# Reordering of the per-batch step across PE, ACT and DVE: attention, projections, quantised layer, PSUM bank assignment, and half-granular row maxima

A Trainium2 kernel in raw Bass, reviewed for correctness before it was run.

## The reference

~~~python
import numpy as np
import jax
import jax.numpy as jnp
def _softmax(x, axis=-1):
    return jax.nn.softmax(x, axis=axis)
def _gelu(x):
    return jax.nn.gelu(x, approximate=True)
def _silu(x):
    return jax.nn.silu(x)
def _sigmoid(x):
    return jax.nn.sigmoid(x)
def _layernorm(x, axis=-1, eps=1e-05):
    m = jnp.mean(x, axis=axis, keepdims=True)
    v = jnp.var(x, axis=axis, keepdims=True)
    return (x - m) / jnp.sqrt(v + eps)
def _scatter_add(tgt, idx, src, axis=0):
    return tgt.at[idx].add(src)
def _segment_sum(src, seg, n):
    return jax.ops.segment_sum(src, seg, n)
kernel_name = 'mk_flamingo_gated_d1_seqx_r2_e99735'
def setup_inputs(seed: int=0):
    np.random.seed(seed)
    _w = jnp.asarray
    def _rec_inputs():
        import jax
        import jax.numpy as jnp
        _rk = jax.random.key(seed)
        x = 7.22e-05 + 1 * jax.random.normal(jax.random.fold_in(_rk, 1), (16, 512, 512), jnp.float32)
        _lenS = 512 - jax.random.randint(jax.random.fold_in(_rk, 7), (16,), 0, max(1, 512 // 4) + 1, jnp.int32)
        _lenS2 = 120 - jax.random.randint(jax.random.fold_in(_rk, 8), (16,), 0, max(1, 120 // 4) + 1, jnp.int32)
        _ctx_768P = jax.random.normal(jax.random.fold_in(_rk, 11), (16, 16, 384), jnp.float32)
        _ctx_768c = jax.random.dirichlet(jax.random.fold_in(_rk, 511), 0.3 * jnp.ones((16,), jnp.float32), (16, 120))
        _ctx_768t = jnp.einsum('bsk,bkd->bsd', _ctx_768c, _ctx_768P)
        _ctx_768t = _ctx_768t * jax.lax.rsqrt(jnp.mean(jnp.square(_ctx_768t)) + 1e-12) * 0.953939
        ctx_768 = -0.000191848 + 0.999787 * (_ctx_768t + 0.3 * jax.random.normal(jax.random.fold_in(_rk, 611), (16, 120, 384), jnp.float32))
        _g = jax.random.normal(jax.random.fold_in(_rk, 9001), (2, 1), jnp.float32)
        _g = jnp.sign(_g) * jnp.maximum(jnp.abs(_g), 1.0) + (_g == 0) * 1.0
        g_xattn = _g[0]
        g_ffn = _g[1]
        return (x, ctx_768, g_xattn, g_ffn)
    x, ctx_768, g_xattn, g_ffn = _rec_inputs()
    def _L0_xattn_setup():
        import math
        import jax, jax.numpy as jnp
        import numpy as np
        B, SQ, SKV = (4, 1024, 1024)
        D_EMBED, D_CROSS, D_ATT, N_HEADS = (512, 384, 512, 16)
        D_HEAD = D_ATT // N_HEADS
        def _split_heads(t):
            b, s, _ = t.shape
            return t.reshape(b, s, N_HEADS, D_HEAD).transpose(0, 2, 1, 3)
        key = jax.random.key(seed)
        ks = jax.random.split(key, 10)
        s_e = 1.0 / math.sqrt(D_EMBED)
        s_c = 1.0 / math.sqrt(D_CROSS)
        s_a = 1.0 / math.sqrt(D_ATT)
        return {'x': jax.random.normal(ks[0], (B, SQ, D_EMBED), jnp.float32), 'y': jax.random.normal(ks[1], (B, SKV, D_CROSS), jnp.float32), 'Wq': jax.random.normal(ks[2], (D_EMBED, D_ATT), jnp.float32) * s_e, 'bq': jax.random.normal(ks[3], (D_ATT,), jnp.float32) * 0.01, 'Wk': jax.random.normal(ks[4], (D_CROSS, D_ATT), jnp.float32) * s_c, 'bk': jax.random.normal(ks[5], (D_ATT,), jnp.float32) * 0.01, 'Wv': jax.random.normal(ks[6], (D_CROSS, D_ATT), jnp.float32) * s_c, 'bv': jax.random.normal(ks[7], (D_ATT,), jnp.float32) * 0.01, 'Wo': jax.random.normal(ks[8], (D_ATT, D_EMBED), jnp.float32) * s_a, 'bo': jax.random.normal(ks[9], (D_EMBED,), jnp.float32) * 0.01}
    _L0_xattn_all = _L0_xattn_setup()
    _L0_xattn_in = {k: v for k, v in _L0_xattn_all.items() if k in ('Wq', 'bq', 'Wk', 'bk', 'Wv', 'bv', 'Wo', 'bo')}
    del _L0_xattn_all
    def _L0_ffn_setup():
        import jax, jax.numpy as jnp
        import numpy as np
        B, S, IN, OUT = (4, 4096, 512, 512)
        EPS = 1e-06
        def _xla_quantized_matmul(x2d, weight_q, weight_scale):
            amax = jnp.max(jnp.abs(x2d), axis=-1, keepdims=True)
            x_scale = jnp.maximum(amax, EPS) / 127.0
            x_q = jnp.clip(jnp.round(x2d / x_scale), -128, 127).astype(jnp.int8)
            acc = jax.lax.dot_general(x_q, weight_q, (((1,), (1,)), ((), ())), preferred_element_type=jnp.int32)
            return acc.astype(jnp.float32) * x_scale * weight_scale[None, :]
        key = jax.random.key(seed)
        k1, k2, k3, k4 = jax.random.split(key, 4)
        x = jax.random.normal(k1, (B, S, IN), dtype=jnp.float32)
        weight_q = jax.random.randint(k2, (OUT, IN), -128, 128, dtype=jnp.int32).astype(jnp.int8)
        weight_scale = jax.random.uniform(k3, (OUT,), dtype=jnp.float32, minval=0.001, maxval=0.01)
        bias = jax.random.normal(k4, (OUT,), dtype=jnp.float32) * 0.01
        return {'x': x, 'weight_q': weight_q, 'weight_scale': weight_scale, 'bias': bias}
    _L0_ffn_all = _L0_ffn_setup()
    _L0_ffn_in = {k: v for k, v in _L0_ffn_all.items() if k in ('weight_q', 'weight_scale', 'bias')}
    del _L0_ffn_all
    return {'x': x, 'ctx_768': ctx_768, 'g_xattn': g_xattn, 'g_ffn': g_ffn, 'L0_xattn_Wq': _L0_xattn_in['Wq'], 'L0_xattn_bq': _L0_xattn_in['bq'], 'L0_xattn_Wk': _L0_xattn_in['Wk'], 'L0_xattn_bk': _L0_xattn_in['bk'], 'L0_xattn_Wv': _L0_xattn_in['Wv'], 'L0_xattn_bv': _L0_xattn_in['bv'], 'L0_xattn_Wo': _L0_xattn_in['Wo'], 'L0_xattn_bo': _L0_xattn_in['bo'], 'L0_ffn_weight_q': _L0_ffn_in['weight_q'], 'L0_ffn_weight_scale': _L0_ffn_in['weight_scale'], 'L0_ffn_bias': _L0_ffn_in['bias']}
def reference(x, ctx_768, g_xattn, g_ffn, L0_xattn_Wq, L0_xattn_bq, L0_xattn_Wk, L0_xattn_bk, L0_xattn_Wv, L0_xattn_bv, L0_xattn_Wo, L0_xattn_bo, L0_ffn_weight_q, L0_ffn_weight_scale, L0_ffn_bias):
    import jax
    import jax.numpy as jnp
    def _L0_xattn_ref(x, y, Wq, bq, Wk, bk, Wv, bv, Wo, bo):
        import math
        import jax, jax.numpy as jnp
        import numpy as np
        B, SQ, SKV = (4, 1024, 1024)
        D_EMBED, D_CROSS, D_ATT, N_HEADS = (512, 384, 512, 16)
        D_HEAD = D_ATT // N_HEADS
        def _split_heads(t):
            b, s, _ = t.shape
            return t.reshape(b, s, N_HEADS, D_HEAD).transpose(0, 2, 1, 3)
        q = _split_heads(x @ Wq + bq)
        k = _split_heads(y @ Wk + bk)
        v = _split_heads(y @ Wv + bv)
        scale = 1.0 / math.sqrt(D_HEAD)
        scores = jnp.einsum('bhqd,bhkd->bhqk', q, k) * scale
        weights = jax.nn.softmax(scores, axis=-1)
        out = jnp.einsum('bhqk,bhkd->bhqd', weights, v)
        out = out.transpose(0, 2, 1, 3).reshape(x.shape[0], x.shape[1], D_ATT)
        return out @ Wo + bo
    def _L0_ffn_ref(x, weight_q, weight_scale, bias):
        import jax, jax.numpy as jnp
        import numpy as np
        B, S, IN, OUT = (4, 4096, 512, 512)
        EPS = 1e-06
        def _xla_quantized_matmul(x2d, weight_q, weight_scale):
            amax = jnp.max(jnp.abs(x2d), axis=-1, keepdims=True)
            x_scale = jnp.maximum(amax, EPS) / 127.0
            x_q = jnp.clip(jnp.round(x2d / x_scale), -128, 127).astype(jnp.int8)
            acc = jax.lax.dot_general(x_q, weight_q, (((1,), (1,)), ((), ())), preferred_element_type=jnp.int32)
            return acc.astype(jnp.float32) * x_scale * weight_scale[None, :]
        orig_shape = x.shape
        x2d = x.reshape(-1, orig_shape[-1])
        out = _xla_quantized_matmul(x2d, weight_q, weight_scale)
        out = out.reshape(*orig_shape[:-1], out.shape[-1])
        out = out + bias
        return out
    x = x + jnp.tanh(g_xattn[0]) * _L0_xattn_ref(_layernorm(x, axis=-1), ctx_768, L0_xattn_Wq, L0_xattn_bq, L0_xattn_Wk, L0_xattn_bk, L0_xattn_Wv, L0_xattn_bv, L0_xattn_Wo, L0_xattn_bo)
    x = x + jnp.tanh(g_ffn[0]) * _L0_ffn_ref(_layernorm(x, axis=-1), L0_ffn_weight_q, L0_ffn_weight_scale, L0_ffn_bias)
    return x
_drawn_inputs = setup_inputs
def setup_inputs(seed=0):
    import zlib
    import numpy as np
    out = dict(_drawn_inputs(seed))
    spreads = {}
    factors = {'L0_xattn_bq': 32.355,
     'L0_xattn_bk': 64.0,
     'L0_xattn_bv': 5.778,
     'L0_xattn_bo': 5.496,
     'L0_ffn_bias': 61.7}
    for name, (base, spread) in spreads.items():
        noise = np.random.default_rng([zlib.crc32(name.encode()), seed]).standard_normal(out[name].shape)
        drawn = base * np.exp(spread * noise) if base else spread * noise
        out[name] = jnp.asarray(drawn.astype(out[name].dtype))
    for name, factor in factors.items():
        out[name] = (out[name] * factor).astype(out[name].dtype)
    return out
~~~

## The kernel before

This version passed the check below.

Parts that the change does not touch are left out, as marked.

~~~python
from contextlib import ExitStack
import numpy as np
import concourse.bass as bass
from concourse import mybir
ALU = mybir.AluOpType
ACT = mybir.ActivationFunctionType
AX = mybir.AxisListType
F32 = mybir.dt.float32
F32R = mybir.dt.float32r
BF16 = mybir.dt.bfloat16
I8 = mybir.dt.int8
I32 = mybir.dt.int32
P = 128
HEADS = 16
DH = 32
ROWG = P // DH
BANK = 512
LN_EPS = 1e-5
Q_EPS = 1e-6
Q_MAX = 127.0
MAGIC = 1.5 * 2.0 ** 23
class Batch:
    def __init__(self, half, parity):
        self.half, self.parity = half, parity
    def nth(self, per, k=0):
        return self.half * (2 * per) + (self.parity * per + k + 1)
    def after(self):
        return Batch(self.half + self.parity, 1 - self.parity)
    def before(self):
        return Batch(self.half - (1 - self.parity), 1 - self.parity)
def wait_apart(engine, semaphore, value, carrier):
    engine.wait_ge(semaphore, value)
    engine.sem_inc(carrier, 1)
def gated_layer(nc, x, ctx_t, consts_f32, consts_bf16, g_xattn, g_ffn, wq, bq, wk, bk, wv, bv, wo, bo,
                wq8, w_scale, w_bias, out):
    B, S, D = x.shape
    PAIRS, _, CT, KEYS2 = ctx_t.shape
    KEYS = KEYS2 // 2
    QT = S // P
    DT = D // P
    SCALE = float(DH) ** -0.5
# ... lines 42 to 44 left out
    with ExitStack() as ctx:
        def sb(name, shape, dt=F32):
            return ctx.enter_context(nc.sbuf_tensor(name, shape, dt))
        def ps(name, shape, dt=F32):
            return ctx.enter_context(nc.psum_tensor(name, shape, dt))
        def sem(name):
            return ctx.enter_context(nc.semaphore(name))
# ... lines 52 to 125 left out
        xb_ready = sem("xb_ready")
        proj_done, x1_ready = sem("proj_done"), sem("x1_ready")
        x1_stats, x1_mean, x1_neg = sem("x1_stats"), sem("x1_mean"), sem("x1_neg")
        x1_pool = sem("x1_pool")
# ... lines 130 to 139 left out
        FIRST, LAST = Batch(0, 0), Batch(PAIRS - 1, 1)
        SECOND, THIRD = FIRST.after(), FIRST.after().after()
        LAST2, LAST3 = LAST.before(), LAST.before().before()
        LOOPS = PAIRS - 2
        wq_stage = probs[:].rearrange("p r s -> p (r s)")
        wo_stage = x1[:].rearrange("p t n -> p (t n)")
        w8_stage = on[0][:].bitcast(I8)
        CONSTS = 13
        PER_Q, PER_K = 12, 12
        QUADS = [slice(r * DH, (r + 1) * DH) for r in range(ROWG)]
        def keys_of(b):
            return slice(b.parity * KEYS, (b.parity + 1) * KEYS)
        @block.sync
        def _(sp):
            def load_x(b, t):
                sp.dma_start(x_in[b.parity][:, t], x_v[b.half * 2 + b.parity, t]).then_inc(x_landed[b.parity][t], 16)
            def store(b, t):
                sp.wait_ge(out_ready, b.nth(QT, t))
                sp.dma_start(out_v[b.half * 2 + b.parity, t], x1[:, t]).then_inc(out_stored[t], 16)
            def load_ctx(pair):
                sp.dma_start(ctx_sb[:], ctx_t[pair]).then_inc(ctx_landed, 16)
            def stack_q(n, g):
                sp.wait_ge(q_split, n.nth(DT, 2 * g + 1))
                for r in range(ROWG):
                    heads = slice(2 * g * ROWG + r, 2 * (g + 1) * ROWG, ROWG)
                    for rows, part in ((QUADS[0], q_hi), (QUADS[1], q_lo), (QUADS[2], q_hi)):
                        sp.dma_start(q_stack[rows, heads].bitcast(F32),
                                     part[QUADS[r]].bitcast(F32)).then_inc(q_stacked[g], 16)
            def stack_k(n):
                for r in range(ROWG):
                    for rows, part in ((QUADS[0], k_hi), (QUADS[1], k_hi), (QUADS[2], k_lo)):
                        sp.dma_start(k_stack[rows, r::ROWG].bitcast(F32),
                                     part[QUADS[r], :, keys_of(n)].bitcast(F32)).then_inc(k_stacked, 16)
            def stack_max(n):
                sp.wait_ge(max_copied, n.nth(1))
                for part in range(2):
                    row = 3 * DH + part
                    sp.dma_start(q_stack[row:row + 1].bitcast(F32),
                                 neg_max_t[part * HEADS:(part + 1) * HEADS].bitcast(F32)).then_inc(max_stacked, 16)
            def const(dst, src):
# ... lines 180 to 206 left out
            stack_max(FIRST)
            def step(i, n, f, tail=True, pair_of_n=None, new_pair=None):
                last = i.before()
                def next_x(t):
                    if f:
# ... lines 212 to 224 left out
                if n:
                    sp.wait_ge(s_done, i.nth(DT, 3))
                    if pair_of_n is not None:
                        sp.wait_ge(k_split, pair_of_n * DT + DT)
                    stack_k(n)
                next_x(3)
                if n:
                    stack_q(n, 1)
                if new_pair is not None:
                    sp.wait_ge(v_done, n.nth(1))
                    load_ctx(new_pair)
# ... lines 236 to 253 left out
        def _(pe):
            PASSES = 3
            def three(out_ap, stat, mov, first=True, last=True):
                for p, (a, b) in enumerate(((0, 0), (0, 1), (1, 0))):
                    ins = pe.matmul(out_ap, stat[a], mov[b], start=first and p == 0, stop=last and p == PASSES - 1)
                return ins
            def turn_x(n, t, bank):
                pe.wait_ge(xn_ready, n.nth(QT, t))
                for c in range(DT):
                    ins = pe.transpose(bank[:, c * P:(c + 1) * P], xn[t % 2][:, c * P:(c + 1) * P], ident_f[:])
                ins.then_inc(x_turned, 1)
            def project_q(n, j, bank, tiles=range(DT)):
                cols = slice(j * P, (j + 1) * P)
                for c in tiles:
                    ins = three(bank[:], (wq_hi[:, c, cols], wq_lo[:, c, cols]), (xt_hi[:, c], xt_lo[:, c]),
                                c == 0, c == DT - 1)
                if tiles[-1] == DT - 1:
                    ins.then_inc(q_done, 1)
            def project_k(j, bank):
                for c in range(CT):
                    ins = pe.matmul(bank[:, 0:KEYS2], wk_sb[:, c, j * P:(j + 1) * P], ctx_sb[:, c],
                                    start=c == 0, stop=c == CT - 1)
                ins.then_inc(k_done, 1)
            def project_v(n, bank):
                for c in range(CT):
                    ins = pe.matmul(bank[0:KEYS, :], ctx_sb[:, c, keys_of(n)], wv_sb[:, c],
                                    start=c == 0, stop=c == CT - 1)
                ins.then_inc(v_done, 1)
            def scores_by_query(n, j):
                pe.wait_ge(q_stacked[j // 2], n.nth(1) * (16 * PER_Q))
                if j > 0:
                    pe.wait_ge(max_done, n.nth(DT, j - 1))
                else:
                    pe.wait_ge(k_stacked, n.nth(1) * (16 * PER_K))
                for t in range(QT):
                    for r in range(ROWG):
                        h = j * ROWG + r
                        ins = pe.matmul(scores[:, r, t * KEYS:(t + 1) * KEYS], q_stack[0:3 * DH, h, t * P:(t + 1) * P],
                                        k_stack[0:3 * DH, h], start=True, stop=True)
                ins.then_inc(a_done, 1)
            def turn_max(n, bank):
                pe.wait_ge(max_split, n.nth(2, 1))
                for t in range(QT):
                    ins = pe.transpose(bank[0:2 * HEADS, t * P:(t + 1) * P],
                                       neg_max[:, t].rearrange("p a h -> p (a h)").bitcast(F32), ident_f[:])
                ins.then_inc(max_turned, 1)
            def scores_by_key(i, j):
                if j == 0:
                    pe.wait_ge(max_stacked, i.nth(1) * 32)
                else:
                    pe.wait_ge(p_ready, i.nth(DT, j - 1))
                for r in range(ROWG):
                    h = j * ROWG + r
                    ins = pe.matmul(scores[0:KEYS, r], k_stack[:, h], q_stack[:, h], start=True, stop=True)
                ins.then_inc(s_done, 1)
            def attend(i, j):
                pe.wait_ge(p_ready, i.nth(DT, j))
                if j > 0:
                    pe.wait_ge(o_copied, i.nth(DT, j - 1))
                    pe.wait_ge(log_done, i.nth(DT, j - 1))
                for r in range(ROWG):
                    g = slice(r * DH, (r + 1) * DH)
                    h = slice((j * ROWG + r) * DH, (j * ROWG + r + 1) * DH)
                    pe.matmul(pv_ps[g, :], v_sb[0:KEYS, h], probs[0:KEYS, r], start=True, stop=True)
                for r in range(ROWG):
                    g = slice(r * DH, (r + 1) * DH)
                    ins = pe.matmul(sum_ps[g, :], ones_f[0:KEYS, :], probs[0:KEYS, r], start=True, stop=True)
                ins.then_inc(pv_done, 1)
            def project_o(i, t, bank):
                toks = slice(t * P, (t + 1) * P)
                for c in range(DT):
                    ins = three(bank[:], (o_hi[:, c, toks], o_lo[:, c, toks]), (wo_hi[:, c], wo_lo[:, c]),
                                c == 0, c == DT - 1)
                ins.then_inc(proj_done, 1)
            def turn_z(i, t, bank):
                pe.wait_ge(z_ready, i.nth(QT, t))
                turned = bank[:, 0:D // 2].bitcast(BF16)
                for c in range(DT):
                    ins = pe.transpose(turned[:, c * P:(c + 1) * P], z_b[t % 2][:, c * P:(c + 1) * P], ident_b[:])
                ins.then_inc(z_turned, 1)
            def quantised_layer(i, t, bank):
                pe.wait_ge(zt_ready, i.nth(QT, t))
                for c in range(DT):
                    ins = pe.matmul(bank[:], zt[t % 2][:, c], w8_b[:, c], start=c == 0, stop=c == DT - 1)
                ins.then_inc(ffn_done, 1)
            def step(i, n, f, tail=True, new_pair=None):
                last = i.before() if tail else None
                scores_by_key(i, 0)
                if tail:
                    quantised_layer(last, 1, bank_a)
                if n:
                    pe.wait_ge(x_split, n.nth(QT, 3))
                    project_q(n, 0, bank_b)
                if tail:
                    pe.wait_ge(u_ready, last.nth(QT, 1))
                    turn_z(last, 2, bank_a)
                scores_by_key(i, 1)
                attend(i, 0)
                if tail:
                    quantised_layer(last, 2, bank_a)
                if n:
                    pe.wait_ge(q_split, n.nth(DT, 0))
                    project_q(n, 1, bank_b, range(DT // 2))
                scores_by_key(i, 2)
                attend(i, 1)
                if n:
                    project_q(n, 1, bank_b, range(DT // 2, DT))
                if tail:
                    pe.wait_ge(u_ready, last.nth(QT, 2))
                    turn_z(last, 3, bank_a)
                scores_by_key(i, 3)
                attend(i, 2)
                if tail:
                    quantised_layer(last, 3, bank_a)
                if n:
                    pe.wait_ge(q_split, n.nth(DT, 1))
                    project_q(n, 2, bank_b)
                attend(i, 3)
                if n:
                    if tail:
                        pe.wait_ge(u_ready, last.nth(QT, 3))
                    project_q(n, 3, bank_a)
                    pe.wait_ge(q_split, n.nth(DT, 2))
                    project_v(n, bank_b)
                pe.wait_ge(o_split, i.nth(DT, 3))
                project_o(i, 0, pv_ps)
                if n:
                    scores_by_query(n, 0)
                project_o(i, 1, sum_ps)
                if n:
                    scores_by_query(n, 1)
                    pe.wait_ge(q_split, n.nth(DT, 3))
                project_o(i, 2, bank_a)
                if n:
                    scores_by_query(n, 2)
                if f:
                    pe.wait_ge(x1_ready, i.nth(QT, 1))
                    turn_x(f, 0, sum_ps)
                if n:
                    pe.wait_ge(v_ready, n.nth(1))
                project_o(i, 3, bank_b)
                if n:
                    scores_by_query(n, 3)
                pe.wait_ge(x1_ready, i.nth(QT, 0))
                turn_z(i, 0, pv_ps)
                if f:
                    pe.wait_ge(x1_ready, i.nth(QT, 2))
                    turn_x(f, 1, bank_a)
                quantised_layer(i, 0, pv_ps)
                if f:
                    pe.wait_ge(x_split, f.nth(QT, 0))
                    turn_x(f, 2, sum_ps)
                pe.wait_ge(x1_ready, i.nth(QT, 3))
                turn_z(i, 1, bank_b)
                if n:
                    if f:
                        pe.wait_ge(x_split, f.nth(QT, 1))
                    turn_max(n, bank_a)
                if f:
                    pe.wait_ge(u_ready, i.nth(QT, 0))
                    turn_x(f, 3, pv_ps)
                if new_pair is not None:
                    pe.wait_ge(max_copied, n.nth(1))
                    pe.wait_ge(ctx_landed, new_pair * 16 + 16)
                    project_k(0, bank_a)
                    pe.wait_ge(zt_ready, i.nth(QT, 1))
                    project_k(1, bank_b)
                    pe.wait_ge(k_split, new_pair * DT + 1)
                    project_k(2, bank_a)
                    pe.wait_ge(k_split, new_pair * DT + 2)
                    project_k(3, bank_b)
                    pe.wait_ge(k_split, new_pair * DT + 4)
            pe.wait_ge(const_landed, 16 * CONSTS)
            turn_x(FIRST, 0, bank_b)
            turn_x(FIRST, 1, bank_a)
            pe.wait_ge(x_split, 1)
            turn_x(FIRST, 2, bank_b)
            pe.wait_ge(x_split, 2)
            turn_x(FIRST, 3, bank_a)
            pe.wait_ge(ctx_landed, 16)
            for j, bank in enumerate((bank_b, bank_a, bank_b, bank_a)):
                if j < 2:
                    pe.wait_ge(x_split, 3 + j)
                else:
                    pe.wait_ge(k_split, j - 1)
                project_k(j, bank)
            pe.wait_ge(w_lo_done, 1)
            pe.wait_ge(k_split, 3)
            project_q(FIRST, 0, bank_b)
            pe.wait_ge(k_split, 4)
            project_q(FIRST, 1, bank_a)
            pe.wait_ge(q_split, 1)
            project_q(FIRST, 2, bank_b)
            pe.wait_ge(q_split, 2)
            project_q(FIRST, 3, bank_a)
            pe.wait_ge(rows_ready, 1)
            scores_by_query(FIRST, 0)
            scores_by_query(FIRST, 1)
            pe.wait_ge(q_split, 3)
            project_v(FIRST, bank_b)
            scores_by_query(FIRST, 2)
            scores_by_query(FIRST, 3)
            pe.wait_ge(q_split, 4)
            turn_max(FIRST, bank_a)
            turn_x(SECOND, 0, pv_ps)
            turn_x(SECOND, 1, sum_ps)
            pe.wait_ge(x_split, QT + 1)
            turn_x(SECOND, 2, pv_ps)
            pe.wait_ge(x_split, QT + 2)
            turn_x(SECOND, 3, sum_ps)
            pe.wait_ge(v_ready, 1)
            pe.wait_ge(rows_ready, 2)
            pe.wait_ge(w_lo_done, 2)
# ... lines 467 to 475 left out
            step(LAST, None, None)
            quantised_layer(LAST, 1, bank_a)
            turn_z(LAST, 2, bank_b)
            pe.wait_ge(u_ready, LAST.nth(QT, 1))
            quantised_layer(LAST, 2, bank_a)
            turn_z(LAST, 3, bank_b)
            pe.wait_ge(u_ready, LAST.nth(QT, 2))
            quantised_layer(LAST, 3, bank_a)
        @block.scalar
        def _(act):
            def normalise(n, t):
                act.wait_ge(x_pool, n.nth(3 * QT, 3 * t + 2))
                act.activation(xn[t % 2][:], x_in[n.parity][:, t], ACT.Identity, scale=ln_rstd[:, t, 0:1],
                               bias=ln_shift[:, t:t + 1]).then_inc(xn_ready, 1)
            def high_x(n, t, bank):
                act.wait_ge(x_turned, n.nth(QT, t))
                act.activation(xt_hi[:, :, t * P:(t + 1) * P], bank[:].rearrange("p (c s) -> p c s", c=DT),
# ... lines 493 to 501 left out
            def copy_max(n, bank):
                act.wait_ge(max_turned, n.nth(1))
                act.activation(neg_max_t[:], bank[0:2 * HEADS], ACT.Copy).then_inc(max_copied, 1)
            def exponentials(i, j):
                act.wait_ge(s_done, i.nth(DT, j))
                if j > 0:
                    act.wait_ge(pv_done, i.nth(DT, j - 1))
                act.activation(probs[0:KEYS], scores[0:KEYS], ACT.Exp, scale=SCALE).then_inc(p_ready, 1)
            def log_sums(i, j):
                act.wait_ge(pv_done, i.nth(DT, j))
                if j > 0:
                    act.wait_ge(o_norm, i.nth(DT, j - 1))
                act.activation(inv_sum[:], sum_ps[:], ACT.Ln).then_inc(log_done, 1)
            def invert_sums(i, j):
                act.wait_ge(log_done, i.nth(DT, j))
                act.activation(inv_sum[:], inv_sum[:], ACT.Exp, scale=-1.0).then_inc(inv_ready, 1)
            def high_o(i, j):
                act.wait_ge(o_norm, i.nth(DT, j))
                act.activation(o_hi[:, j], on[j % 2][:], ACT.Copy).then_inc(o_hi_done, 1)
            def centre(i, t):
                act.wait_ge(x1_neg, i.nth(QT, t))
                if t >= 2:
                    act.wait_ge(z_ready, i.nth(QT, t - 2))
                act.activation(cen[t % 2][:], x1[:, t], ACT.Identity, bias=neg_mean[:, t:t + 1]).then_inc(cen_ready, 1)
            def integers(i, t):
                act.wait_ge(scaled, i.nth(QT, t))
                act.activation(z_b[t % 2][:], cen[t % 2][:], ACT.Copy, bias=-MAGIC).then_inc(z_ready, 1)
            def copy_zt(i, t, bank):
                act.wait_ge(z_turned, i.nth(QT, t))
                act.activation(zt[t % 2][:].rearrange("p c s -> p (c s)"), bank[:, 0:D // 2].bitcast(BF16),
                               ACT.Copy).then_inc(zt_ready, 1)
            def step(i, n, f, tail=True, new_pair=None):
                last = i.before() if tail else None
                exponentials(i, 0)
                if tail:
                    integers(last, 2)
                    centre(last, 3)
                if n:
                    high_q(n, 0, bank_b)
                if tail:
                    copy_zt(last, 2, bank_a)
                log_sums(i, 0)
                exponentials(i, 1)
                invert_sums(i, 0)
                high_o(i, 0)
                if tail:
                    integers(last, 3)
                log_sums(i, 1)
                exponentials(i, 2)
                if n:
                    high_q(n, 1, bank_b)
                invert_sums(i, 1)
                high_o(i, 1)
                if tail:
                    copy_zt(last, 3, bank_a)
                log_sums(i, 2)
                exponentials(i, 3)
                invert_sums(i, 2)
                high_o(i, 2)
                log_sums(i, 3)
                invert_sums(i, 3)
                high_o(i, 3)
                if n:
                    high_q(n, 2, bank_b)
                    high_q(n, 3, bank_a)
                if f:
                    normalise(f, 0)
                    normalise(f, 1)
                centre(i, 0)
                integers(i, 0)
                centre(i, 1)
                if f:
                    high_x(f, 0, sum_ps)
                centre(i, 2)
                if f:
                    normalise(f, 2)
                copy_zt(i, 0, pv_ps)
                if f:
                    high_x(f, 1, bank_a)
                    normalise(f, 3)
                integers(i, 1)
                if f:
                    high_x(f, 2, sum_ps)
                if n:
                    copy_max(n, bank_a)
                copy_zt(i, 1, bank_b)
                if f:
                    high_x(f, 3, pv_ps)
                if new_pair is not None:
                    for j, bank in enumerate((bank_a, bank_b, bank_a, bank_b)):
                        high_k(new_pair, j, bank)
            def high_w(hi, stage):
                act.activation(hi[:].rearrange("p c n -> p (c n)"), stage, ACT.Copy).then_inc(w_hi_done, 1)
            normalise(FIRST, 0)
            normalise(FIRST, 1)
            high_x(FIRST, 0, bank_b)
            normalise(FIRST, 2)
            high_x(FIRST, 1, bank_a)
            normalise(FIRST, 3)
            act.wait_ge(wq_landed, 16)
            high_w(wq_hi, wq_stage)
            high_x(FIRST, 2, bank_b)
            high_x(FIRST, 3, bank_a)
            act.wait_ge(const_landed, 16 * CONSTS)
            act.activation(gates[:], gates[:], ACT.Tanh).then_inc(gates_ready, 1)
# ... lines 607 to 617 left out
            copy_max(FIRST, bank_a)
            high_x(SECOND, 0, pv_ps)
            normalise(SECOND, 2)
            high_x(SECOND, 1, sum_ps)
            normalise(SECOND, 3)
            high_x(SECOND, 2, pv_ps)
            high_x(SECOND, 3, sum_ps)
            act.wait_ge(w_lo_done, 1)
            step(FIRST, SECOND, THIRD, tail=False, new_pair=1)
# ... lines 627 to 634 left out
            step(LAST, None, None)
            integers(LAST, 2)
            centre(LAST, 3)
            copy_zt(LAST, 2, bank_b)
            integers(LAST, 3)
            copy_zt(LAST, 3, bank_b)
        @block.vector
        def _(dve):
            def x_statistics(n, t):
                dve.wait_ge(x_landed[n.parity][t], (n.half + 1) * 16)
                dve.bn_stats(ln_stats[:, t, 0], x_in[n.parity][:, t]).then_inc(x_stats, 1)
                wait_apart(dve, x_stats, n.nth(QT, t), dve_waits)
                dve.bn_aggr(ln_mv[:, t, 0], ln_stats[:, t, 0]).then_inc(x_mean, 1)
            def low_x(n, t, bank):
                dve.wait_ge(xt_hi_done, n.nth(QT, t))
                cols = slice(t * P, (t + 1) * P)
                dve.tensor_tensor(xt_lo[:, :, cols], bank[:].rearrange("p (c s) -> p c s", c=DT),
                                  xt_hi[:, :, cols].bitcast(F32), ALU.subtract).then_inc(x_split, 1)
            def low_k(pair, j, bank):
                dve.wait_ge(k_hi_done, pair * DT + (j + 1))
                dve.scalar_tensor_tensor(out=k_lo[:, j], in0=bank[:, 0:KEYS2], scalar=bk_c[:, j:j + 1],
                                         in1=k_hi[:, j].bitcast(F32), op0=ALU.add, op1=ALU.subtract).then_inc(k_split, 1)
            def low_q(n, j, bank):
                dve.wait_ge(q_hi_done, n.nth(DT, j))
                dve.scalar_tensor_tensor(out=q_lo[:, j % 2], in0=bank[:], scalar=bq_c[:, j:j + 1],
                                         in1=q_hi[:, j % 2].bitcast(F32), op0=ALU.add, op1=ALU.subtract).then_inc(q_split, 1)
            def bias_v(n, bank):
                dve.wait_ge(v_done, n.nth(1))
                dve.tensor_tensor(v_sb[0:KEYS], bank[0:KEYS], bv_r[0:KEYS], ALU.add).then_inc(v_ready, 1)
            def maxima(n, j):
                dve.wait_ge(a_done, n.nth(DT, j))
                dve.tensor_reduce(row_max[:, :, j * ROWG:(j + 1) * ROWG].rearrange("p t r -> p r t"),
                                  scores[:, :, 0:QT * KEYS].rearrange("p r (t k) -> p r t k", t=QT),
                                  AX.X, ALU.max).then_inc(max_done, 1)
            def split_maxima(n):
                dve.wait_ge(max_done, n.nth(DT, 3))
                dve.tensor_scalar(neg_max[:, :, 0], row_max[:], -1.0, None, ALU.mult).then_inc(max_split, 1)
                dve.wait_ge(max_split, n.nth(2, 0))
                dve.scalar_tensor_tensor(out=neg_max[:, :, 1], in0=row_max[:], scalar=-1.0,
                                         in1=neg_max[:, :, 0].bitcast(F32), op0=ALU.mult,
                                         op1=ALU.subtract).then_inc(max_split, 1)
            def copy_o(i, j):
                dve.wait_ge(pv_done, i.nth(DT, j))
                if j >= 2:
                    dve.wait_ge(o_split, i.nth(DT, j - 2))
                dve.tensor_copy(on[j % 2][:], pv_ps[:]).then_inc(o_copied, 1)
            def normalise_o(i, j):
                dve.wait_ge(o_copied, i.nth(DT, j))
                dve.wait_ge(inv_ready, i.nth(DT, j))
                dve.tensor_tensor(on[j % 2][:], on[j % 2][:], inv_sum[:], ALU.mult).then_inc(o_norm, 1)
            def residual(i, t, bank):
                dve.wait_ge(proj_done, i.nth(QT, t))
                dve.wait_ge(xb_ready, i.nth(QT, t))
                dve.tensor_tensor(x1[:, t], bank[:], x1[:, t], ALU.add).then_inc(x1_ready, 1)
                dve.wait_ge(x1_ready, i.nth(QT, t))
                dve.bn_stats(ln_stats[:, t, 1], x1[:, t]).then_inc(x1_stats, 1)
                wait_apart(dve, x1_stats, i.nth(QT, t), dve_waits)
                dve.bn_aggr(ln_mv[:, t, 1], ln_stats[:, t, 1]).then_inc(x1_mean, 1)
                dve.wait_ge(x1_mean, i.nth(QT, t))
                dve.tensor_scalar(neg_mean[:, t:t + 1], ln_mv[:, t, 1, 0:1], -1.0, None, ALU.mult).then_inc(x1_neg, 1)
            def quantise(i, t):
                col = slice(t, t + 1)
                def done(k):
                    dve.wait_ge(quant_steps, i.nth(5 * QT, 5 * t + k))
                dve.wait_ge(cen_ready, i.nth(QT, t))
                dve.tensor_reduce(q_amax[:, col], cen[t % 2][:], AX.X, ALU.max,
                                  apply_absolute_value=True).then_inc(quant_steps, 1)
                done(0)
                dve.wait_ge(x1_pool, i.nth(2 * QT, 2 * t + 1))
                dve.tensor_scalar(q_top[:, col], q_amax[:, col], ln_rstd[:, t, 1:2], Q_EPS, ALU.mult,
                                  ALU.max).then_inc(quant_steps, 1)
                done(1)
                dve.reciprocal(q_rec[:, col], q_top[:, col]).then_inc(quant_steps, 1)
# ... lines 708 to 712 left out
                dve.tensor_scalar(cen[t % 2][:], cen[t % 2][:], q_mul[:, col], MAGIC, ALU.mult,
                                  ALU.add).then_inc(scaled, 1)
            def dequantise(i, t, bank, first=False):
                dve.wait_ge(ffn_done, i.nth(QT, t))
                if t == 1:
                    dve.wait_ge(out_ready, i.nth(QT, 0))
                elif t >= 2:
                    dve.wait_ge(out_ready, i.nth(QT, t - 2))
                elif not first:
                    dve.wait_ge(out_ready, i.before().nth(QT, 2))
                dve.scalar_tensor_tensor(out=u_sb[t % 2][:], in0=bank[:], scalar=q_xs[:, t:t + 1], in1=gws_r[:],
                                         op0=ALU.mult, op1=ALU.mult).then_inc(u_ready, 1)
            def step(i, n, f, tail=True, new_pair=None):
                last = i.before() if tail else None
                first = not tail
                if tail:
                    quantise(last, 2)
                    dequantise(last, 1, bank_a)
                if n:
                    low_q(n, 0, bank_b)
                if tail:
                    quantise(last, 3)
                copy_o(i, 0)
                if tail:
                    dequantise(last, 2, bank_a)
                normalise_o(i, 0)
                copy_o(i, 1)
                if n:
                    low_q(n, 1, bank_b)
                normalise_o(i, 1)
                if f:
                    x_statistics(f, 0)
                copy_o(i, 2)
                if tail:
                    dequantise(last, 3, bank_a)
                normalise_o(i, 2)
                if f:
                    x_statistics(f, 1)
                copy_o(i, 3)
                normalise_o(i, 3)
                if n:
                    low_q(n, 2, bank_b)
                    low_q(n, 3, bank_a)
                if f:
                    x_statistics(f, 2)
                if n:
                    bias_v(n, bank_b)
                residual(i, 0, pv_ps)
                if n:
                    maxima(n, 0)
                residual(i, 1, sum_ps)
                quantise(i, 0)
                if n:
                    maxima(n, 1)
                residual(i, 2, bank_a)
                if f:
                    x_statistics(f, 3)
                if n:
                    maxima(n, 2)
                residual(i, 3, bank_b)
                if f:
                    low_x(f, 0, sum_ps)
                quantise(i, 1)
                if n:
                    maxima(n, 3)
                    split_maxima(n)
                if f:
                    low_x(f, 1, bank_a)
                dequantise(i, 0, pv_ps, first)
                if f:
                    low_x(f, 2, sum_ps)
                    low_x(f, 3, pv_ps)
                if new_pair is not None:
                    for j, bank in enumerate((bank_a, bank_b, bank_a, bank_b)):
                        low_k(new_pair, j, bank)
            dve.memset(half_neg[:], -0.5)
            dve.memset(ones_f[:], 1.0)
            dve.memset(k_stack[3 * DH:].bitcast(F32), 1.0).then_inc(rows_ready, 1)
            for t in range(QT):
                x_statistics(FIRST, t)
            low_x(FIRST, 0, bank_b)
            low_x(FIRST, 1, bank_a)
            low_x(FIRST, 2, bank_b)
            low_x(FIRST, 3, bank_a)
            dve.wait_ge(const_landed, 16 * CONSTS)
            for j, bank in enumerate((bank_b, bank_a, bank_b, bank_a)):
                low_k(0, j, bank)
            low_q(FIRST, 0, bank_b)
            low_q(FIRST, 1, bank_a)
            low_q(FIRST, 2, bank_b)
            maxima(FIRST, 0)
            low_q(FIRST, 3, bank_a)
            dve.wait_ge(gates_ready, 1)
            dve.wait_ge(wo_landed, 16)
            dve.tensor_scalar(wo_stage, wo_stage, gates[:, 0:1], None, ALU.mult).then_inc(wo_gated, 1)
            maxima(FIRST, 1)
            bias_v(FIRST, bank_b)
            for t in range(QT):
                x_statistics(SECOND, t)
            maxima(FIRST, 2)
            maxima(FIRST, 3)
            split_maxima(FIRST)
            low_x(SECOND, 0, pv_ps)
            low_x(SECOND, 1, sum_ps)
            low_x(SECOND, 2, pv_ps)
            low_x(SECOND, 3, sum_ps)
            dve.tensor_scalar(gbo_r[:], gbo_r[:], gates[:, 0:1], None, ALU.mult)
            dve.tensor_scalar(gws_r[:], gws_r[:], gates[:, 1:2], None, ALU.mult)
# ... lines 821 to 833 left out
            step(LAST, None, None)
            quantise(LAST, 2)
            dequantise(LAST, 1, bank_a)
            quantise(LAST, 3)
            dequantise(LAST, 2, bank_a)
            dequantise(LAST, 3, bank_a)
        @block.gpsimd
        def _(pool):
# ... lines 842 to 854 left out
            def bias_x(i, t, first):
                pool.wait_ge(xn_ready, i.nth(QT, t))
                if not first:
                    pool.wait_ge(out_stored[t], i.before().nth(1) * 16)
                pool.tensor_tensor(x1[:, t], x_in[i.parity][:, t], gbo_r[:], ALU.add).then_inc(xb_ready, 1)
            def low_o(i, j):
# ... lines 861 to 865 left out
            def add_out(i, t):
                pool.wait_ge(x1b_ready, i.nth(QT, t))
                pool.wait_ge(u_ready, i.nth(QT, t))
                pool.tensor_tensor(x1[:, t], x1[:, t], u_sb[t % 2][:], ALU.add).then_inc(out_ready, 1)
            def step(i, n, f, tail=True, new_pair=None):
                last = i.before() if tail else None
                first = not tail
                if tail:
                    bias_x1(last, 2)
# ... lines 875 to 927 left out
def kernel(x, ctx_768, g_xattn, g_ffn, L0_xattn_Wq, L0_xattn_bq, L0_xattn_Wk, L0_xattn_bk, L0_xattn_Wv, L0_xattn_bv,
# ... lines 929 to 935 left out
    B, KEYS, DC = ctx_768.shape
# ... lines 937 to 946 left out
    aps = {n: nc.dram_tensor(f"in_{n}", a.shape, mybir.dt.from_np(a.dtype), kind="ExternalInput").ap()
           for n, a in arrays.items()}
    aps["out"] = nc.dram_tensor("out_x", x.shape, F32, kind="ExternalOutput").ap()
# ... lines 950 to 953 left out
~~~

## The change

The change reschedules the software-pipelined step so the engines wait on each other less. The row-maximum pass is split into two-head halves, so PE can refill one pair of score banks while DVE reduces the other. The query and value projections for the next batch are spread differently between the attention groups, and V is projected before the last attention group, so `bias_v` gains a wait on `pv_done`. Banks a and b swap roles in the output projection and x transposes, and ACT and DVE are reordered to match.

~~~diff
--- before.py
+++ after.py
@@ -280,18 +280,19 @@
                                     start=c == 0, stop=c == CT - 1)
                 ins.then_inc(v_done, 1)
             def scores_by_query(n, j):
                 pe.wait_ge(q_stacked[j // 2], n.nth(1) * (16 * PER_Q))
-                if j > 0:
-                    pe.wait_ge(max_done, n.nth(DT, j - 1))
-                else:
+                if j == 0:
                     pe.wait_ge(k_stacked, n.nth(1) * (16 * PER_K))
-                for t in range(QT):
-                    for r in range(ROWG):
-                        h = j * ROWG + r
-                        ins = pe.matmul(scores[:, r, t * KEYS:(t + 1) * KEYS], q_stack[0:3 * DH, h, t * P:(t + 1) * P],
-                                        k_stack[0:3 * DH, h], start=True, stop=True)
-                ins.then_inc(a_done, 1)
+                for half in range(2):
+                    if j > 0:
+                        pe.wait_ge(max_done, n.nth(2 * DT, 2 * (j - 1) + half))
+                    for t in range(QT):
+                        for r in (2 * half, 2 * half + 1):
+                            h = j * ROWG + r
+                            ins = pe.matmul(scores[:, r, t * KEYS:(t + 1) * KEYS], q_stack[0:3 * DH, h, t * P:(t + 1) * P],
+                                            k_stack[0:3 * DH, h], start=True, stop=True)
+                    ins.then_inc(a_done, 1)
             def turn_max(n, bank):
                 pe.wait_ge(max_split, n.nth(2, 1))
                 for t in range(QT):
                     ins = pe.transpose(bank[0:2 * HEADS, t * P:(t + 1) * P],
@@ -342,74 +343,72 @@
                 if tail:
                     quantised_layer(last, 1, bank_a)
                 if n:
                     pe.wait_ge(x_split, n.nth(QT, 3))
-                    project_q(n, 0, bank_b)
+                    project_q(n, 0, bank_b, range(DT // 2))
+                scores_by_key(i, 1)
+                attend(i, 0)
+                if n:
+                    project_q(n, 0, bank_b, range(DT // 2, DT))
                 if tail:
                     pe.wait_ge(u_ready, last.nth(QT, 1))
                     turn_z(last, 2, bank_a)
-                scores_by_key(i, 1)
-                attend(i, 0)
-                if tail:
-                    quantised_layer(last, 2, bank_a)
-                if n:
-                    pe.wait_ge(q_split, n.nth(DT, 0))
-                    project_q(n, 1, bank_b, range(DT // 2))
                 scores_by_key(i, 2)
                 attend(i, 1)
-                if n:
-                    project_q(n, 1, bank_b, range(DT // 2, DT))
+                if tail:
+                    quantised_layer(last, 2, bank_a)
+                if n:
+                    pe.wait_ge(q_split, n.nth(DT, 0))
+                    project_q(n, 1, bank_b)
+                scores_by_key(i, 3)
+                attend(i, 2)
                 if tail:
                     pe.wait_ge(u_ready, last.nth(QT, 2))
                     turn_z(last, 3, bank_a)
-                scores_by_key(i, 3)
-                attend(i, 2)
+                if n:
+                    pe.wait_ge(q_split, n.nth(DT, 1))
+                    project_v(n, bank_b)
+                attend(i, 3)
                 if tail:
                     quantised_layer(last, 3, bank_a)
                 if n:
-                    pe.wait_ge(q_split, n.nth(DT, 1))
+                    pe.wait_ge(v_ready, n.nth(1))
                     project_q(n, 2, bank_b)
-                attend(i, 3)
-                if n:
                     if tail:
                         pe.wait_ge(u_ready, last.nth(QT, 3))
                     project_q(n, 3, bank_a)
-                    pe.wait_ge(q_split, n.nth(DT, 2))
-                    project_v(n, bank_b)
                 pe.wait_ge(o_split, i.nth(DT, 3))
                 project_o(i, 0, pv_ps)
+                project_o(i, 1, sum_ps)
                 if n:
                     scores_by_query(n, 0)
-                project_o(i, 1, sum_ps)
+                    pe.wait_ge(q_split, n.nth(DT, 2))
+                project_o(i, 2, bank_b)
                 if n:
                     scores_by_query(n, 1)
                     pe.wait_ge(q_split, n.nth(DT, 3))
-                project_o(i, 2, bank_a)
+                project_o(i, 3, bank_a)
                 if n:
                     scores_by_query(n, 2)
                 if f:
                     pe.wait_ge(x1_ready, i.nth(QT, 1))
                     turn_x(f, 0, sum_ps)
-                if n:
-                    pe.wait_ge(v_ready, n.nth(1))
-                project_o(i, 3, bank_b)
+                    pe.wait_ge(x1_ready, i.nth(QT, 2))
+                    turn_x(f, 1, bank_b)
                 if n:
                     scores_by_query(n, 3)
                 pe.wait_ge(x1_ready, i.nth(QT, 0))
                 turn_z(i, 0, pv_ps)
                 if f:
-                    pe.wait_ge(x1_ready, i.nth(QT, 2))
-                    turn_x(f, 1, bank_a)
-                quantised_layer(i, 0, pv_ps)
-                if f:
                     pe.wait_ge(x_split, f.nth(QT, 0))
                     turn_x(f, 2, sum_ps)
                 pe.wait_ge(x1_ready, i.nth(QT, 3))
+                if n:
+                    turn_max(n, bank_a)
+                quantised_layer(i, 0, pv_ps)
+                if f:
+                    pe.wait_ge(x_split, f.nth(QT, 1))
                 turn_z(i, 1, bank_b)
-                if n:
-                    if f:
-                        pe.wait_ge(x_split, f.nth(QT, 1))
-                    turn_max(n, bank_a)
                 if f:
                     pe.wait_ge(u_ready, i.nth(QT, 0))
                     turn_x(f, 3, pv_ps)
                 if new_pair is not None:
@@ -535,29 +534,29 @@
                 exponentials(i, 0)
                 if tail:
                     integers(last, 2)
                     centre(last, 3)
-                if n:
-                    high_q(n, 0, bank_b)
-                if tail:
-                    copy_zt(last, 2, bank_a)
                 log_sums(i, 0)
                 exponentials(i, 1)
                 invert_sums(i, 0)
+                if n:
+                    high_q(n, 0, bank_b)
+                if tail:
+                    copy_zt(last, 2, bank_a)
                 high_o(i, 0)
                 if tail:
                     integers(last, 3)
                 log_sums(i, 1)
                 exponentials(i, 2)
+                invert_sums(i, 1)
                 if n:
                     high_q(n, 1, bank_b)
-                invert_sums(i, 1)
                 high_o(i, 1)
-                if tail:
-                    copy_zt(last, 3, bank_a)
                 log_sums(i, 2)
                 exponentials(i, 3)
                 invert_sums(i, 2)
+                if tail:
+                    copy_zt(last, 3, bank_a)
                 high_o(i, 2)
                 log_sums(i, 3)
                 invert_sums(i, 3)
                 high_o(i, 3)
@@ -567,24 +566,22 @@
                 if f:
                     normalise(f, 0)
                     normalise(f, 1)
                 centre(i, 0)
+                centre(i, 1)
+                if f:
+                    high_x(f, 0, sum_ps)
+                    high_x(f, 1, bank_b)
+                    normalise(f, 2)
                 integers(i, 0)
-                centre(i, 1)
-                if f:
-                    high_x(f, 0, sum_ps)
+                copy_zt(i, 0, pv_ps)
+                if f:
+                    normalise(f, 3)
+                    high_x(f, 2, sum_ps)
+                if n:
+                    copy_max(n, bank_a)
                 centre(i, 2)
-                if f:
-                    normalise(f, 2)
-                copy_zt(i, 0, pv_ps)
-                if f:
-                    high_x(f, 1, bank_a)
-                    normalise(f, 3)
                 integers(i, 1)
-                if f:
-                    high_x(f, 2, sum_ps)
-                if n:
-                    copy_max(n, bank_a)
                 copy_zt(i, 1, bank_b)
                 if f:
                     high_x(f, 3, pv_ps)
                 if new_pair is not None:
@@ -659,16 +656,20 @@
                 dve.scalar_tensor_tensor(out=q_lo[:, j % 2], in0=bank[:], scalar=bq_c[:, j:j + 1],
                                          in1=q_hi[:, j % 2].bitcast(F32), op0=ALU.add, op1=ALU.subtract).then_inc(q_split, 1)
             def bias_v(n, bank):
                 dve.wait_ge(v_done, n.nth(1))
+                if n is not FIRST:
+                    dve.wait_ge(pv_done, n.before().nth(DT, 3))
                 dve.tensor_tensor(v_sb[0:KEYS], bank[0:KEYS], bv_r[0:KEYS], ALU.add).then_inc(v_ready, 1)
             def maxima(n, j):
-                dve.wait_ge(a_done, n.nth(DT, j))
-                dve.tensor_reduce(row_max[:, :, j * ROWG:(j + 1) * ROWG].rearrange("p t r -> p r t"),
-                                  scores[:, :, 0:QT * KEYS].rearrange("p r (t k) -> p r t k", t=QT),
-                                  AX.X, ALU.max).then_inc(max_done, 1)
+                for half in range(2):
+                    heads = slice(j * ROWG + 2 * half, j * ROWG + 2 * half + 2)
+                    dve.wait_ge(a_done, n.nth(2 * DT, 2 * j + half))
+                    dve.tensor_reduce(row_max[:, :, heads].rearrange("p t r -> p r t"),
+                                      scores[:, 2 * half:2 * half + 2, 0:QT * KEYS].rearrange("p r (t k) -> p r t k", t=QT),
+                                      AX.X, ALU.max).then_inc(max_done, 1)
             def split_maxima(n):
-                dve.wait_ge(max_done, n.nth(DT, 3))
+                dve.wait_ge(max_done, n.nth(2 * DT, 2 * DT - 1))
                 dve.tensor_scalar(neg_max[:, :, 0], row_max[:], -1.0, None, ALU.mult).then_inc(max_split, 1)
                 dve.wait_ge(max_split, n.nth(2, 0))
                 dve.scalar_tensor_tensor(out=neg_max[:, :, 1], in0=row_max[:], scalar=-1.0,
                                          in1=neg_max[:, :, 0].bitcast(F32), op0=ALU.mult,
@@ -727,58 +728,57 @@
                 first = not tail
                 if tail:
                     quantise(last, 2)
                     dequantise(last, 1, bank_a)
-                if n:
-                    low_q(n, 0, bank_b)
                 if tail:
                     quantise(last, 3)
                 copy_o(i, 0)
+                normalise_o(i, 0)
+                if n:
+                    low_q(n, 0, bank_b)
+                copy_o(i, 1)
+                normalise_o(i, 1)
                 if tail:
                     dequantise(last, 2, bank_a)
-                normalise_o(i, 0)
-                copy_o(i, 1)
                 if n:
                     low_q(n, 1, bank_b)
-                normalise_o(i, 1)
                 if f:
                     x_statistics(f, 0)
                 copy_o(i, 2)
-                if tail:
-                    dequantise(last, 3, bank_a)
                 normalise_o(i, 2)
                 if f:
                     x_statistics(f, 1)
+                if n:
+                    bias_v(n, bank_b)
                 copy_o(i, 3)
                 normalise_o(i, 3)
+                if tail:
+                    dequantise(last, 3, bank_a)
                 if n:
                     low_q(n, 2, bank_b)
                     low_q(n, 3, bank_a)
                 if f:
                     x_statistics(f, 2)
-                if n:
-                    bias_v(n, bank_b)
                 residual(i, 0, pv_ps)
+                residual(i, 1, sum_ps)
                 if n:
                     maxima(n, 0)
-                residual(i, 1, sum_ps)
+                residual(i, 2, bank_b)
+                if n:
+                    maxima(n, 1)
                 quantise(i, 0)
-                if n:
-                    maxima(n, 1)
-                residual(i, 2, bank_a)
-                if f:
+                residual(i, 3, bank_a)
+                if n:
+                    maxima(n, 2)
+                if f:
+                    low_x(f, 0, sum_ps)
                     x_statistics(f, 3)
-                if n:
-                    maxima(n, 2)
-                residual(i, 3, bank_b)
-                if f:
-                    low_x(f, 0, sum_ps)
-                quantise(i, 1)
                 if n:
                     maxima(n, 3)
                     split_maxima(n)
                 if f:
-                    low_x(f, 1, bank_a)
+                    low_x(f, 1, bank_b)
+                quantise(i, 1)
                 dequantise(i, 0, pv_ps, first)
                 if f:
                     low_x(f, 2, sum_ps)
                     low_x(f, 3, pv_ps)
~~~

## The check

The check is the build for the chip, then a run in the instruction-level simulator with its race detector on. The run must end, and the outputs must be finite and agree with the reference within bounds. The ways it can end:

A. it passes
B. a data race: two accesses to the same memory (SBUF, PSUM or DRAM) that nothing orders, a PSUM bank conflict among them
C. a semaphore race: a wait that different increments can meet, or an increment or clear that is not ordered with a wait and can change what the wait sees
D. deadlock or hang: instructions wait on each other for ever, whether the build finds the cycle, the simulator stops, or the run times out
E. NaN or inf turns up in an output or on the way
F. wrong values: finite, but they differ from the reference by more than the check allows
G. a read of memory that was never written or still holds another tile's data, or an access out of bounds
H. the build refuses the kernel: no space, an operand or instruction that the hardware rules do not allow, or a check of the builder such as low-precision accumulation
I. the chip stops the program with an error

## The review, before the run

**Half-granular maxima.** `a_done` and `max_done` now rise 8 times per batch. Every visible wait uses `nth(2 * DT, ...)`: `2 * j + half` in `maxima`, `2 * (j - 1) + half` in `scores_by_query`, and `2 * DT - 1` in `split_maxima`. The prologue uses the same helpers. Half 0 covers r = 0,1 and half 1 covers r = 2,3, so PE and DVE work in different banks. Safe.

**v_sb.** `project_v(n)` now precedes `attend(i, 3)`, which still reads the old V. `bias_v` waits `pv_done, n.before().nth(DT, 3)`, and PE waits `v_ready` before `project_q(n, 2, bank_b)`. The prologue passes the FIRST object itself, so the identity test holds. Safe.

**bank_b in a middle step.**
- `project_q` 0, then `q_split` 0, then `project_q` 1.
- `q_split` 1, then `project_v`, `v_ready`, `project_q` 2.
- `q_split` 2, then `project_o` 2, `x1_ready` 2, `turn_x(f, 1)`.
- `x_split` 1, then `turn_z(i, 1)`.

Every handover has a wait. Splitting `project_q(n, 0)` around an attend leaves its accumulation group alone in its bank.

**bank_a in a middle step.** `u_ready` 1, 2 and 3 guard the quantised layer and `project_q(n, 3)`. `q_split` 3 guards `project_o(i, 3)`, and `x1_ready` 3 guards `turn_max`. Safe while n exists.

**Deadlock.** The visible PE, ACT and DVE orders, walked together, close no cycle. The doubt is the unseen Pool and SP order. `x_statistics(f, 1)` now precedes `dequantise(last, 3, bank_a)` on DVE. It would hang if SP stored tile 3 before loading x tile 1, or if Pool ran `add_out(last, 3)` before `bias_x(i, 1)`.

**z_b, cen, zt, xn.** Each reuse follows a wait that ACT has already made, such as `z_turned`, `scaled` or `x_turned`. Safe.

**Drain steps, n or f None.** This area deserves the least trust, because waits inside `if n:` and `if f:` disappear.

*pv_ps entering `step(LAST, None, None)`.* In the LAST2 step f is None, so `turn_x(f, 3, pv_ps)` and its `u_ready, i.nth(QT, 0)` wait are absent. The last PE use of `pv_ps` is `quantised_layer(i, 0, pv_ps)`. DVE reads that result in `dequantise(i, 0, pv_ps, first)`, its last work of the step.

In the LAST step, PE then runs `scores_by_key(i, 0)`, `quantised_layer(last, 1, bank_a)`, `scores_by_key(i, 1)` and `attend(i, 0)`, which overwrites `pv_ps`. The waits PE meets on the way are:
- `max_stacked`, which comes from `split_maxima`, earlier than the dequantise on DVE.
- `zt_ready` for tile 1, which comes from `quantise(i, 1)`, also earlier on DVE.
- `p_ready` 0, from ACT's `exponentials(i, 0)`, which stands before `integers(last, 2)`, ACT's first wait on later DVE work.

None of these covers the dequantise. The old order put `pe.wait_ge(u_ready, last.nth(QT, 1))` before `attend(i, 0)`, and that implied `u_ready` 0. The change moves that wait after the attend. In all other steps `x_split, n.nth(QT, 3)` covers the bank, but here n is None.

The only escape is SP issuing `store(LAST2, 0)` before `stack_max(LAST)`. That is unlikely, since it would delay the critical path. Real timing leaves DVE a wide margin, so the values would be right, but the read and the write are unordered. The Trainium skill's PSUM page treats a TensorE write and a VectorE read of one bank and quadrant at once as a collision.

*bank_a in the same step.* The `u_ready, last.nth(QT, 3)` wait sits under `if n:`. `dequantise(last, 3, bank_a)` moved behind `normalise_o(i, 3)`, so `o_split` 3 no longer implies it through DVE order. `project_o(i, 3, bank_a)` is then ordered only if Pool runs `add_out(last, 3)` before `low_o(i, 3)`.

**Numerics, shapes, dtypes.** The arithmetic is unchanged. The reduce takes [128, 2, 4, 120] to [128, 2, 4], which matches its output view.

A 14%, B 69%, C 2%, D 10%, E 1%, F 2%, G 1%, H 1%, I 0%.

Forecast: B.

## The result

The version failed with a data race.

~~~text
PsumBankConflict: PSUM bank conflict (core 0): PE WRITE(pv_ps) and the earlier DVE READ(pv_ps) both use PSUM bank 4, partitions 0-31, and nothing orders them: the earlier instruction is DVE instruction #1237 and engine PE is only synchronized with DVE instructions through #1236. Two engines may not access one 2048-byte PSUM bank within the same 32-partition quadrant at the same time, reads included and whether or not their bytes overlap (here partitions 0-127 on DVE and 0-31 on PE): the bank is one single-ported RAM per partition and the hardware does not arbitrate. On trn2 the NEFF runs to completion and NRT reports TRAINIUM_NC_ERROR_TYPE_PSUM_COLLISION (NRT_EXEC_COMPLETED_WITH_ERR, code 1004), a colliding read can return corrupted data and a colliding Activation or DVE write is mostly dropped; measured for every pairing of a PE write, an Activation read or write and a DVE read or write in one block, clean across quadrants and across banks. Order the two with a semaphore wait, or put them on different banks. (neuron-cc's scheduler fences such pairs, in a pass concourse does not run; Tile serializes the accesses to each PSUM bank.)
Prior Instruction I-4466 : DVE TensorScalarPtr wait:S[out_ready]>=55 out=[dt.float32@u_sb0_set:[[512, 128], [1, 512]]] in=[dt.float32@pv_ps_set:[[512, 128], [1, 512]], dt.float32@q_xs_set:[[4, 128], [1, 1]], dt.float32@gws_r_set:[[512, 128], [1, 512]]] op0=AluOpType.mult reverse0=False op1=AluOpType.mult reverse1=False apply_transpose=False is_tensor_scalar_addr=False is_scalar_tensor_tensor=True is_tensor_tensor_scan=False negate_second_output=False  update:S[u_ready]++1
Current Instruction I-2457 :  PE Matmult wait:S[p_ready]>=61 out=[dt.float32@pv_ps_set:[[512, 32], [1, 512]]] in=[dt.float32@probs_set:[[2048, 120], [1, 512]], dt.float32@v_sb_set:[[512, 120], [1, 32]]] start_tensor_calc=True stop_tensor_calc=True tile_size=(128, 32) tile_position=(0, 0) 
~~~

## The repair

A later version passed the same check. Against the failing version:

~~~diff
--- before.py
+++ after.py
@@ -339,18 +339,20 @@
                 ins.then_inc(ffn_done, 1)
             def step(i, n, f, tail=True, new_pair=None):
                 last = i.before() if tail else None
                 scores_by_key(i, 0)
                 if tail:
                     quantised_layer(last, 1, bank_a)
                 if n:
                     pe.wait_ge(x_split, n.nth(QT, 3))
                     project_q(n, 0, bank_b, range(DT // 2))
+                else:
+                    pe.wait_ge(u_ready, last.nth(QT, 0))
                 scores_by_key(i, 1)
                 attend(i, 0)
                 if n:
                     project_q(n, 0, bank_b, range(DT // 2, DT))
                 if tail:
                     pe.wait_ge(u_ready, last.nth(QT, 1))
                     turn_z(last, 2, bank_a)
                 scores_by_key(i, 2)
                 attend(i, 1)
~~~

## Why

**The fault.** PE overwrites `pv_ps` in the last step without a wait that covers DVE's preceding read of that bank.

The two instructions can be named by their semaphore counts. With 16 batches there are 8 pairs, so `LAST` is `Batch(7, 1)` and `LAST2` is `Batch(7, 0)`.

- The matmul waits `p_ready` >= 61. `LAST.nth(4, 0)` is 7·8 + 4 + 0 + 1 = 61, so it belongs to `attend(LAST, 0)`. Its output on partitions 0-31 is the r = 0 slice.
- The DVE read waits `out_ready` >= 55. In `dequantise`, the tile 0 wait is `i.before().nth(QT, 2)`. For `LAST2` the batch before is `Batch(6, 1)`, which gives 48 + 4 + 2 + 1 = 55. So it is `dequantise(LAST2, 0, pv_ps, first)`, which also fits the output `u_sb0`.

Before `attend(LAST, 0)` PE passes the waits of `scores_by_key(i, 0)`, `quantised_layer(last, 1, bank_a)` and `scores_by_key(i, 1)`.

- `max_stacked` goes back to `split_maxima`, earlier on DVE.
- `zt_ready` for tile 1 goes back to `quantise(i, 1)`, which stands directly before the dequantise on DVE.
- `p_ready` comes from ACT's first operation of the step.

The tool agrees: PE is synchronized with DVE through #1236, and the unordered read is #1237, the very next instruction.

The earlier kernel was safe here because `pe.wait_ge(u_ready, last.nth(QT, 1))` and its `turn_z` stood before `attend(i, 0)`. DVE runs in order, so the tile 1 count also covered tile 0. The change moved that pair below `attend(i, 0)`.

In every other step with a tail, `pe.wait_ge(x_split, n.nth(QT, 3))` covers the bank: that count comes from `low_x(f, 3, pv_ps)`, which follows the dequantise on DVE. The wait sits under `if n:`, and in `step(LAST, None, None)` it vanishes.

**The repair.** It adds one branch, an `else:` with `pe.wait_ge(u_ready, last.nth(QT, 0))`. For `last` = `LAST2` that is `u_ready` >= 57, the count reached by the increment on the flagged DVE instruction itself.

PE therefore cannot reach `attend(LAST, 0)` before the read completes. This cures the fault by a true ordering. The branch needs no `tail` test, since among the calls printed n is None only in the last step, which has a tail.

The split maxima, the bank a and b swap, the moved `project_v`, and the new wait in `bias_v` stay as they were. None of them is involved.

**What is not settled.** The repaired version passes without any new wait for `project_o(i, 3, bank_a)` in the last step, so that pair is ordered by something else. Pool's order of `add_out` and `low_o` would do it, but those lines are left out. No run shows whether the two `pv_ps` accesses overlapped in time.

## On a chip

The hazard is real on a chip, because no semaphore orders the matmul's write after the DVE read. The Trainium skill's PSUM page says that such an overlap in one bank and quadrant is not arbitrated, ends the run with status 1004 and mostly corrupts the colliding read. Whether the two would meet in time in this kernel is not shown.

## The review in hindsight

The review was right, down to the pair of instructions. The deciding step was to run the last step with its guards removed: "This area deserves the least trust, because waits inside `if n:` and `if f:` disappear." It then listed each wait PE still meets before `attend(i, 0)` and traced it back to work that does not depend on the dequantise: two to earlier places on DVE, and `p_ready` to an ACT operation that stands before ACT's first wait on later DVE work. It also named the moved `u_ready` wait that had covered the bank before.

One side remark went beyond the evidence. "Real timing leaves DVE a wide margin, so the values would be right" was not measured. The second doubt, on `bank_a` at `project_o(i, 3, bank_a)`, did not materialise: the repaired version keeps that code and passes. The review had rightly left it hanging on Pool's order. The doubt about deadlock is closed the same way, since the repair keeps the new orders on all engines.

## What to carry to other kernels

When a wait is moved in a hand-synchronised schedule, list every bank it protected by implication, including reads that come earlier on the same in-order engine. Then replay the first and last steps of the pipeline with every `if n:`, `if f:` and `if tail:` wait whose condition is false there taken out, since a bank covered in the steady state can lose its only cover there. For each PSUM bank that two engines share, find a wait that reaches the last access itself; reaching the instruction before it is not enough.
